# A change to a kernel

A Trainium2 kernel in Tile for eight cores. Each change is traced through the code before it is run; then its result is given, and at the end why.

## The inputs

From the reference program:

~~~python
kernel_name = 'mk_decoder_preln_d1_seqx_r8_5bb291'
~~~

The reference program's inputs, by name, type and shape, before any split over the cores:

~~~text
x: bfloat16 [8, 256, 128]
ctx_1024: bfloat16 [8, 256, 128]
L0_attn_norm_w: bfloat16 [128]
L0_attn_Wq: bfloat16 [128, 1024]
L0_attn_Wkv: bfloat16 [128, 2048]
L0_attn_Wout: bfloat16 [1024, 128]
L0_attn_Wg: bfloat16 [128, 16]
L0_ffn_Wg: bfloat16 [128, 12]
L0_ffn_Wup: bfloat16 [12, 128, 512]
L0_ffn_bup: bfloat16 [12, 512]
L0_ffn_Wdown: bfloat16 [12, 512, 128]
L0_ffn_bdown: bfloat16 [12, 128]
~~~

## The kernel

This version passes the check below.

~~~python
import numpy as np
import ml_dtypes
from concourse import bass, mybir
F32 = mybir.dt.float32
BF16 = mybir.dt.bfloat16
ALU = mybir.AluOpType
ACT = mybir.ActivationFunctionType
AX = mybir.AxisListType
EPS_LN = 1e-5
EPS_RMS = float(np.finfo(np.float32).eps)
NEG = -1e30
def input_shard_spec():
    b = ("core_a", "core_b", "hbm")
    return {"x": (b, None, None), "ctx_1024": (b, None, None)}
def _swap(a):
    return a.reshape(a.shape[:-1] + (a.shape[-1] // 2, 2))[..., ::-1].reshape(a.shape)
def _tables():
    d, half = 8, 4
    base = (np.arange(0, d, 2) + 0.4 * d) / (1.4 * d)
    pos = np.arange(256)
    sc = base[None, :] ** (pos / 512.0)[:, None]
    inv = 1.0 / 10000.0 ** (np.arange(half) / half)
    th = pos[:, None] * inv[None, :]
    gam = 1.0 - np.exp(np.linspace(np.log(1 / 32.0), np.log(1 / 512.0), 16))
    gp = gam[None, :] ** pos[:, None]
    sign = np.tile([-1.0, 1.0], 4)
    def tab(s, g):
        c = np.repeat(np.cos(th) * s, 2, -1)[:, None, :] * g[:, :, None]
        n = (np.repeat(np.sin(th) * s, 2, -1) * sign)[:, None, :] * g[:, :, None]
        return c.reshape(256, 128), n.reshape(256, 128)
    kc, ks = tab(1.0 / sc, 1.0 / gp)
    qc, qs = tab(sc, gp)
    out = [t.reshape(2, 128, 128).transpose(1, 0, 2) for t in (kc, ks, qc, _swap(qs))]
    return np.stack(out, 1)
def _consts():
    i = np.arange(128)
    lo = i % 64
    hi = 64 + i % 64
    ident = np.eye(128)
    mask_r = np.where(i[None, :] <= i[:, None], 0.0, NEG)
    mask_c = mask_r.T
    tri = (i[:, None] <= i[None, :]).astype(np.float64)
    ones = np.ones((128, 128))
    sel = np.zeros((128, 4, 128))
    for h in range(4):
        sel[h, h, :] = -1.0
        sel[64 + h, h, :] = -1.0
    cols = [
        ident,
        ident[lo],
        ident[hi],
        mask_r[lo],
        mask_r[hi][:, 64:128],
        mask_c[lo][:, 0:64],
        mask_c[hi],
        tri,
        ones,
        sel.reshape(128, 512),
    ]
    return np.concatenate(cols, 1).astype(ml_dtypes.bfloat16), _tables().astype(ml_dtypes.bfloat16)
ORDER = """
kp:D:0 q01:P:0 Eq01:A:0 kv0:G:0 kv1:G:0 k01:P:0 q25:P:0 k23:P:0 Ek01:D:0 Ek23:D:0 q67:P:0 k47:P:0 v01:P:0
Eq25:A:0 s00:P:0 Eq67:D:0 Ev01:D:0 zz01:P:0 g:P:0 Ek47:A:0 neg:A:0 Abt:A:0 Ezz01:A:0 s01:P:0 s101:P:0 Ds00:D:0
mt00:P:0 Dg:D:0 Ds01:D:0 Ag:A:0 Dmt00:A:0 s100:P:0 v00:P:0 mt10:P:0 td00:P:0 Ev00:A:0 Dmt10:A:0 wb01:G:0
wa01:D:0 Ds101:D:0 Ds100:D:0 wc01:D:0 Atd00:A:0 zz00:P:0 td10:P:0 Ezz00:A:0 pv00:P:0 mt01:P:0 zz11:P:0
Atd10:A:0 Dmt01:A:0 wa00:D:0 pv10:P:0 v11:P:0 s111:P:0 Ezz11:A:0 Ev11:A:0 Gg:G:0 wg0:G:0 Dpv00:D:0 Dwo:G:0
wb00:G:0 wg1:G:0 wc00:G:0 wg2:G:0 Dpv10:D:0 Ds111:D:0 s110:P:0 ot00:P:0 ot10:P:0 to0:P:0 Eot00:A:0 Eot10:A:0
Ato0:A:0 wa11:G:0 wb11:G:0 Ds110:D:0 ya0:P:0 yb0:P:0 v10:P:0 Dxc0:D:0 Dprod0:D:0 mt11:P:0 td01:P:0 Ev10:A:0
Asq0:A:0 Dmt11:A:0 Grs20:A:0 Atd01:A:0 td11:P:0 to1:P:0 Atd11:A:0 Ato1:A:0 zz10:P:0 pv01:P:0 Dtr0:D:0
Dtr20:D:0 Dtr30:D:0 Dx30:D:0 Gxm0:G:0 Dbn0:D:0 Dag0:D:0 Dve0:D:0 Grs30:G:0 wc11:D:0 Dz30:D:0 z3T0:P:0
Dpv01:D:0 Ezz10:A:0 wb10:G:0 wa10:G:0 wc10:G:0 pv11:P:0 Az30:A:0 Dz3f0:A:0 Atab:A:0 up02:P:0 lg0:P:0 ot01:P:0
Dpv11:D:0 Dra0:D:0 Drb0:D:0 Eot01:A:0 Drc0:D:0 Ath0:A:0 Drd0:D:0 Dre0:D:0 Drf0:D:0 Drg0:D:0 Drh0:D:0 up00:P:0
ot11:P:0 Eot11:A:0 ya1:P:0 yb1:P:0 Dxc1:D:0 Dri0:D:0 Dprod1:D:0 Drj0:D:0 Ag00:A:0 Asq1:A:0 Grs21:G:0 Dtr1:D:0
Dtr21:D:0 Dtr31:D:0 Dx31:D:0 Gxm1:G:0 up01:P:0 Ag01:A:0 up03:P:0 dn00:P:0 Dbn1:D:0 Df00:D:0 Dag1:D:0 Dve1:D:0
up04:P:2 dn01:P:0 Ag02:A:0 Ag03:A:0 Ag04:A:0 dn02:P:0 up05:P:0 Grs31:G:0 Df01:D:0 Dz31:D:0 Df02:D:0 z3T1:P:0
Az31:A:0 Dz3f1:A:0 Ag05:A:0 dn03:P:0 lg1:P:0 Dra1:D:0 Drb1:D:0 Drc1:D:0 Ath1:A:0 Df03:D:0 Gac0:G:0 up11:P:0
up10:P:0 Ag10:A:0 Ag11:A:0 dn04:P:0 up15:P:0 dn05:P:0 up13:P:0 Dre1:D:0 Drd1:D:0 Drf1:D:0 Drg1:D:0 Drh1:D:0
Df04:D:0 Dri1:D:0 Drj1:D:0 Df05:D:0 up12:P:0 Ag13:A:0 Ag12:A:0 dn10:P:0 dn11:P:0 Df10:D:0 Df11:D:0 up14:P:0
dn12:P:0 dn13:P:0 Df12:D:0 Df13:D:0 Ag15:A:0 Ag14:A:0 dn14:P:0 dn15:P:0 Gac1:G:0 Df14:D:0 Df15:D:0
"""
def kernel(tc, ins, outs):
    nc = tc.nc
    x_d, ctx_d = ins["x"], ins["ctx_1024"]
    out_d = outs[0]
    pack_np, tab_np = _consts()
    tab_np = tab_np.reshape(128, 1024)
    cst_np = np.concatenate([tab_np[:, :512], pack_np, tab_np[:, 512:]], 1)
    cst_d = nc.inline_tensor(cst_np, name="ccst")
    id_d = nc.inline_tensor(np.eye(128, dtype=np.float32), name="cident")
    import contextlib
    with contextlib.ExitStack() as st:
        cp = st.enter_context(tc.tile_pool(name="cp", bufs=1))
        wk = st.enter_context(tc.tile_pool(name="wk", bufs=2))
        hp = st.enter_context(tc.tile_pool(name="hp", bufs=6))
        psA = st.enter_context(tc.tile_pool(name="psA", bufs=3, space=bass.MemoryType.PSUM))
        psO = st.enter_context(tc.tile_pool(name="psO", bufs=2, space=bass.MemoryType.PSUM))
        E = mybir.EngineType
        st.enter_context(tc.manual_schedule(engines={E.PE, E.Activation, E.DVE, E.Pool, E.SP}))
        def tl(shape, dt, name, pool=cp):
            return pool.tile(list(shape), dt, name=name)
        x_bf = tl([128, 2, 128], BF16, "x_bf")
        nc.sync.dma_start(out=x_bf[:], in_=x_d[0].rearrange("(t p) d -> p t d", p=128))
        wq = tl([128, 1024], BF16, "wq")
        wkv = tl([128, 2048], BF16, "wkv")
        id32 = tl([128, 128], F32, "id32")
        nc.scalar.dma_start(out=id32[:], in_=id_d[:, :])
        nc.sync.dma_start(out=wq[:, 0:512], in_=ins["L0_attn_Wq"][:, 0:512])
        nw = tl([128, 1], BF16, "nw")
        nc.scalar.dma_start(out=nw[:], in_=ins["L0_attn_norm_w"][:].unsqueeze(1))
        nc.scalar.preload_act_table_set("natural_log_exp_and_others")
        ctx = tl([128, 2, 128], BF16, "ctx")
        nc.scalar.dma_start(out=ctx[:], in_=ctx_d[0].rearrange("(t p) d -> p t d", p=128))
        nc.sync.dma_start(out=wkv[:, 0:512], in_=ins["L0_attn_Wkv"][:, 0:512])
        cst = tl([128, 2560], BF16, "cst")
        nc.scalar.dma_start(out=cst[:, 0:512], in_=cst_d[:, 0:512])
        ktab = cst[:, 0:512].rearrange("p (a t d) -> p a t d", a=2, t=2)
        pack = cst[:, 512:2048]
        qtab = cst[:, 2048:2560].rearrange("p (a t d) -> p a t d", a=2, t=2)
        nc.sync.dma_start(out=wq[:, 512:1024], in_=ins["L0_attn_Wq"][:, 512:1024])
        nc.sync.dma_start(out=cst[:, 512:1408], in_=cst_d[:, 512:1408])
        nc.sync.dma_start(out=wkv[:, 512:1024], in_=ins["L0_attn_Wkv"][:, 512:1024])
        awg = tl([128, 16], BF16, "awg")
        nc.sync.dma_start(out=wkv[:, 1024:2048], in_=ins["L0_attn_Wkv"][:, 1024:2048])
        nc.sync.dma_start(out=cst[:, 1408:2560], in_=cst_d[:, 1408:2560])
        nc.sync.dma_start(out=awg[:], in_=ins["L0_attn_Wg"][:, :])
        fwg = tl([128, 12], BF16, "fwg")
        nc.sync.dma_start(out=fwg[:], in_=ins["L0_ffn_Wg"][:, :])
        w127 = tl([12, 512], BF16, "w127")
        nc.sync.dma_start(out=w127[:], in_=ins["L0_ffn_Wup"][:, 127, :])
        n127 = tl([12, 512], BF16, "n127")
        neg_d = nc.dram_tensor("neg_d", [12, 512], BF16)
        wup = tl([128, 12, 512], BF16, "wup")
        nc.sync.dma_start(out=wup[127:128, :, :], in_=ins["L0_ffn_bup"][:, :].unsqueeze(0))
        def load_up(g):
            es = slice(4 * g, 4 * g + 4)
            for a, b in ((0, 112), (112, 127)):
                nc.sync.dma_start(out=wup[a:b, es, :], in_=ins["L0_ffn_Wup"][es, a:b].rearrange("e d h -> d e h"))
        load_up(0)
        woa = tl([128, 8, 129], BF16, "woa")
        zwarm = tl([128, 512], BF16, "zwarm")
        nc.vector.memset(zwarm[:], 0.0)
        z3t = tl([128, 2, 128], BF16, "z3t")
        nc.gpsimd.memset(z3t[:], 1.0)
        bdn = tl([128, 12, 128], BF16, "bdn")
        nc.gpsimd.memset(bdn[:], 0.0)
        nc.sync.dma_start(out=bdn[0:1], in_=ins["L0_ffn_bdown"][:, :].unsqueeze(0))
        row0 = tl([128, 128], BF16, "row0")
        nc.gpsimd.memset(row0[:], 0.0)
        nc.gpsimd.memset(row0[0:1, :], 1.0)
        wdn = tl([128, 12, 4, 128], BF16, "wdn")
        def load_dn(g):
            es = slice(4 * g, 4 * g + 4)
            nc.sync.dma_start(out=wdn[:, es, :, :], in_=ins["L0_ffn_Wdown"][es].rearrange("e (c p) d -> p e c d", p=128))
        ident = pack[:, 0:128]
        id_a, id_b = pack[:, 128:256], pack[:, 256:384]
        mr_a, mr_b = pack[:, 384:512], pack[:, 512:576]
        mc_a, mc_b = pack[:, 576:640], pack[:, 640:768]
        tri = pack[:, 768:896]
        ones = pack[:, 896:1024]
        sel = pack[:, 1024:1536].rearrange("p (h j) -> p h j", h=4)
        epsc = tl([128, 1], F32, "epsc")
        nc.gpsimd.memset(epsc[:], EPS_LN)
        phalf = tl([128, 1], F32, "phalf")
        nc.gpsimd.memset(phalf[:], -0.5)
        va = tl([128, 2, 16, 65], BF16, "va")
        nc.gpsimd.memset(va[:, :, :, 64:65], 1.0)
        mxs = {}
        for gg in range(2):
            for t in range(2):
                mxs[gg, t] = tl([128, 2, 64], BF16, f"mx{gg}{t}")
                nc.gpsimd.memset(mxs[gg, t][:], 0.0)
        def warm(n):
            wp = psA.tile([128, 2, 512], F32, name="warm", tag="A")
            for i in range(n):
                nc.tensor.matmul(wp[:, i % 2, :], zwarm[:, 0:128], zwarm[:], start=True, stop=True)
        warm(8)
        st6 = tl([128, 2, 6], F32, "st6")
        mv1 = tl([128, 2, 2], F32, "mv1")
        for t in range(2):
            nc.vector.bn_stats(out=st6[:, t, :], in_=x_bf[:, t, :])
        for t in range(2):
            nc.vector.bn_aggr(out=mv1[:, t, :], in_=st6[:, t, :])
        ve1 = tl([128, 2], F32, "ve1")
        nc.vector.tensor_scalar(ve1[:], mv1[:, :, 1], 1.0 + EPS_RMS, EPS_RMS * EPS_LN, ALU.mult, ALU.add)
        rs1 = tl([128, 2], F32, "rs1")
        nc.scalar.activation(rs1[:], ve1[:], ACT.Ln)
        nc.scalar.activation(rs1[:], rs1[:], ACT.Exp, scale=-0.5)
        xm = tl([128, 2, 128], F32, "xm")
        for t in range(2):
            nc.vector.tensor_scalar(xm[:, t, :], x_bf[:, t, :], mv1[:, t, 0:1], None, ALU.subtract)
        nw32 = tl([128, 1], F32, "nw32")
        nc.vector.tensor_copy(nw32[:], nw[:])
        z1 = tl([128, 2, 128], F32, "z1")
        nc.vector.tensor_scalar(z1[:, 0, :], xm[:, 0, :], rs1[:, 0:1], None, ALU.mult)
        nc.scalar.mul(z1[:, 1, :], xm[:, 1, :], rs1[:, 1:2])
        zt = tl([128, 256], BF16, "zt")
        for t in range(2):
            zt_ps = psO.tile([128, 128], F32, name="zt_ps", tag="O")
            nc.tensor.transpose(zt_ps[:], z1[:, t, :], id32[:])
            dst = zt[:, t * 128 : t * 128 + 128]
            if t == 0:
                nc.vector.tensor_scalar(dst, zt_ps[:], nw32[:], None, ALU.mult)
            else:
                nc.scalar.mul(dst, zt_ps[:], nw32[:])
        F = {}
        PS = {}
        def task(f):
            F[f.__name__] = f
            return f
        def put(name, f):
            F[name] = f
        def copy_on(eng, out, in_):
            if eng == "A":
                nc.scalar.copy(out, in_)
            else:
                nc.vector.tensor_copy(out, in_)
        fill = [0]
        def big():
            p = psA.tile([128, 2, 512], F32, name="bigps", tag="A")
            for _ in range(fill[0]):
                nc.tensor.matmul(p[:, 0, :], zwarm[:, 0:128], zwarm[:], start=True, stop=True)
            return p
        def small(shape, dt=F32):
            return psO.tile(list(shape), dt, name="smallps", tag="O")
        qt = tl([128, 8, 256], BF16, "qt")
        kt = tl([128, 8, 256], BF16, "kt")
        def proj_mm(name, w, c0, n, bank):
            def mm(_):
                p = small([128, 2, 256]) if bank == "O" else big()
                v = p[:] if bank == "O" else p[:].rearrange("p b (c n) -> p (b c) n", c=2)
                for c in range(n):
                    cc = c0 + c
                    nc.tensor.matmul(v[:, c, :], w[:, cc * 128 : cc * 128 + 128], zt[:], start=True, stop=True)
                PS[name] = v[:, 0:n, :]
            put(name, mm)
            dst = qt if w is wq else kt
            put("E" + name, lambda eng: copy_on(eng, dst[:, c0 : c0 + n, :], PS[name]))
        proj_mm("q01", wq, 0, 2, "O")
        proj_mm("k01", wkv, 0, 2, "O")
        proj_mm("k23", wkv, 2, 2, "A")
        proj_mm("q25", wq, 2, 4, "A")
        proj_mm("q67", wq, 6, 2, "O")
        proj_mm("k47", wkv, 4, 4, "A")
        def v_stage(t, hf):
            name = f"v{t}{hf}"
            def mm(_):
                p = small([128, 8, 64])
                nc.tensor.matmul(
                    p[:], zt[:, t * 128 : t * 128 + 128], wkv[:, 1024 + hf * 512 : 1536 + hf * 512], start=True, stop=True
                )
                PS[name] = p
            put(name, mm)
            put("E" + name, lambda eng: copy_on(eng, va[:, t, hf * 8 : hf * 8 + 8, 0:64], PS[name][:]))
        for t in range(2):
            for hf in range(2):
                v_stage(t, hf)
        ga = tl([128, 2, 16], F32, "ga")
        gc = tl([128, 2, 16], F32, "gc")
        @task
        def g(_):
            p = small([128, 2, 16])
            for t in range(2):
                nc.tensor.matmul(p[:, t, :], zt[:, t * 128 : t * 128 + 128], awg[:], start=True, stop=True)
            PS["g"] = p
        put("Dg", lambda _: nc.vector.tensor_scalar(gc[:], PS["g"][:], -80.0, None, ALU.max))
        put("Ag", lambda _: nc.scalar.activation(ga[:], gc[:], ACT.Exp, scale=-1.0))
        put("Gg", lambda e: (nc.vector if e == "D" else nc.gpsimd).tensor_scalar(ga[:], ga[:], 1.0, None, ALU.add))
        kp = tl([128, 2, 128], BF16, "kp")
        kp2 = tl([128, 2, 128], BF16, "kp2")
        kv = [tl([128, 16, 8, 8], BF16, f"kv{t}") for t in range(2)]
        zz = {}
        wr = {}
        for t in range(2):
            for hf in range(2):
                zz[t, hf] = tl([128, 512], BF16, f"zz{t}{hf}")
                wr[t, hf] = tl([128, 8, 8, 8], BF16, f"wr{t}{hf}")
        wr2 = {}
        @task
        def kp_(e):
            V = nc.vector if e == "D" else nc.gpsimd
            V.tensor_tensor(kp[:], ctx[:], ktab[:, 0], ALU.mult)
            for t in range(2):
                V.tensor_tensor(
                    kp2[:, t].rearrange("p (c two) -> p c two", two=2),
                    ctx[:, t].rearrange("p (c two) -> p c two", two=2)[:, :, ::-1],
                    ktab[:, 1, t].rearrange("p (c two) -> p c two", two=2),
                    ALU.mult,
                )
            V.tensor_tensor(kp[:], kp[:], kp2[:], ALU.add)
        put("kp", kp_)
        def eng_of(e):
            return nc.vector if e == "D" else nc.gpsimd
        def kv_stage(t):
            put(
                f"kv{t}",
                lambda e: eng_of(e).tensor_tensor(
                    kv[t][:],
                    ctx[:, t].rearrange("p (h e) -> p h e", e=8).unsqueeze(3).to_broadcast([128, 16, 8, 8]),
                    kp[:, t].rearrange("p (h d) -> p h d", d=8).unsqueeze(2).to_broadcast([128, 16, 8, 8]),
                    ALU.mult,
                ),
            )
        def zz_stage(t, hf):
            def mm(_):
                p = small([128, 512])
                sl = lambda tt: kv[tt][:].rearrange("p h e d -> p (h e d)")[:, hf * 512 : hf * 512 + 512]
                if t == 1:
                    nc.tensor.matmul(p[:], ones, sl(0), start=True, stop=False)
                nc.tensor.matmul(p[:], tri, sl(t), start=(t == 0), stop=True)
                PS["zz", t, hf] = p
            put(f"zz{t}{hf}", mm)
            put(f"Ezz{t}{hf}", lambda e: copy_on(e, zz[t, hf][:], PS["zz", t, hf][:]))
            h0 = 8 * hf
            def wa(e):
                z4 = zz[t, hf][:].rearrange("p (h e d) -> p h e d", h=8, e=8)
                qc = qtab[:, 0, t].rearrange("p (h d) -> p h d", d=8)[:, h0 : h0 + 8]
                eng_of(e).tensor_tensor(wr[t, hf][:], z4, qc.unsqueeze(2).to_broadcast([128, 8, 8, 8]), ALU.mult)
            def wb(e):
                w2 = tl([128, 8, 8, 8], BF16, "wr2", wk)
                wr2[t, hf] = w2
                for par in range(2):
                    z4s = zz[t, hf][:].rearrange("p (h e dd two) -> p h e dd two", h=8, e=8, two=2)[:, :, :, :, 1 - par]
                    qs = qtab[:, 1, t].rearrange("p (h dd two) -> p h dd two", dd=4, two=2)[:, h0 : h0 + 8, :, par]
                    eng_of(e).tensor_tensor(
                        w2[:].rearrange("p h e (dd two) -> p h e dd two", two=2)[:, :, :, :, par],
                        z4s,
                        qs.unsqueeze(2).to_broadcast([128, 8, 8, 4]),
                        ALU.mult,
                    )
            put(f"wa{t}{hf}", wa)
            put(f"wb{t}{hf}", wb)
            put(
                f"wc{t}{hf}",
                lambda e: eng_of(e).tensor_tensor(wr[t, hf][:], wr[t, hf][:], wr2[t, hf][:], ALU.add),
            )
        for t in range(2):
            kv_stage(t)
            for hf in range(2):
                zz_stage(t, hf)
        def neg(e):
            if e == "A":
                nc.scalar.mul(n127[:], w127[:], -1.0)
            else:
                nc.vector.tensor_scalar(n127[:], w127[:], -1.0, None, ALU.mult)
            nc.sync.dma_start(out=neg_d[:, :], in_=n127[:])
            nc.sync.dma_start(out=woa[:, :, 0:128], in_=ins["L0_attn_Wout"].rearrange("(c p) d -> p c d", p=128))
            load_up(1)
            load_up(2)
            load_dn(0)
        def wg_stage(g):
            es = slice(4 * g, 4 * g + 4)
            def wg(_):
                nc.gpsimd.dma_start(
                    out=wup[0:127, es, :],
                    in_=neg_d[es, :].unsqueeze(0).to_broadcast([127, 4, 512]),
                    accum_op=ALU.add,
                )
                if g == 2:
                    nc.gpsimd.memset(wdn[:, 4:12, 0, 0:1], 0.0)
                    load_dn(1)
                    load_dn(2)
            put(f"wg{g}", wg)
        put("neg", neg)
        for g in range(3):
            wg_stage(g)
            put(f"xg{g}", lambda _: None)
        put("negd", lambda _: None)
        def dwo(e):
            wm = tl([128, 8], F32, "wm")
            if e == "D":
                nc.vector.tensor_reduce(wm[:], woa[:, :, 0:128], AX.X, ALU.add)
                nc.vector.tensor_scalar(woa[:, :, 128], wm[:], 1.0 / 128, None, ALU.mult)
                return
            tree = tl([128, 8, 64], F32, "wtree")
            nc.gpsimd.tensor_tensor(tree[:], woa[:, :, 0:64], woa[:, :, 64:128], ALU.add)
            for n in (32, 16, 8, 4, 2):
                nc.gpsimd.tensor_tensor(tree[:, :, 0:n], tree[:, :, 0:n], tree[:, :, n : 2 * n], ALU.add)
            nc.gpsimd.tensor_tensor(wm[:], tree[:, :, 0], tree[:, :, 1], ALU.add)
            nc.gpsimd.tensor_scalar(woa[:, :, 128], wm[:], 1.0 / 128, None, ALU.mult)
        put("Dwo", dwo)
        fwg32 = tl([128, 12], F32, "fwg32")
        put("Abt", lambda _: nc.scalar.copy(fwg32[:], fwg[:]))
        put("Atab", lambda _: nc.scalar.preload_act_table(ACT.Gelu))
        ot = {(gg, t): tl([128, 4, 128], BF16, f"ot{gg}{t}") for gg in range(2) for t in range(2)}
        def rows(par):
            return slice(par * 64, par * 64 + 64)
        def q_of(h, t):
            return qt[rows(h % 2), h // 2, t * 128 : t * 128 + 128]
        def k_of(h, t):
            return kt[rows(h % 2), h // 2, t * 128 : t * 128 + 128]
        def mask_rows(dst, par):
            r = rows(par)
            nc.tensor.matmul(dst, id_a[r], mr_a[r], start=True, stop=False)
            nc.tensor.matmul(dst[:, 64:128], id_b[r], mr_b[r], start=False, stop=False)
        def mask_cols(dst, par):
            r = rows(par)
            nc.tensor.matmul(dst[:, 0:64], id_a[r], mc_a[r], start=False, stop=False)
            nc.tensor.matmul(dst, id_b[r], mc_b[r], start=False, stop=False)
        def s_stages(gg):
            def s0(_):
                p = big()[:].rearrange("p b (i n) -> p b i n", i=4)
                for i in range(4):
                    for par in range(2):
                        mask_rows(p[:, par, i, :], par)
                    for par in range(2):
                        h = 8 * gg + 2 * i + par
                        nc.tensor.matmul(p[:, par, i, :], q_of(h, 0), k_of(h, 0), start=False, stop=True)
                PS["s0", gg] = p
            put(f"s0{gg}", s0)
            put(
                f"Ds0{gg}",
                lambda _: nc.vector.tensor_reduce(mxs[gg, 0][:, :, 0:4], PS["s0", gg], AX.X, ALU.max),
            )
            def s1_stage(a):
                def s1(_):
                    p = big()[:].rearrange("p b (i n) -> p b i n", i=2)
                    for i2 in range(2):
                        for par in range(2):
                            mask_rows(p[:, par, i2, 128:256], par)
                        for par in range(2):
                            h = 8 * gg + 4 * a + 2 * i2 + par
                            nc.tensor.matmul(p[:, par, i2, 128:256], q_of(h, 1), k_of(h, 1), start=False, stop=True)
                        for par in range(2):
                            h = 8 * gg + 4 * a + 2 * i2 + par
                            nc.tensor.matmul(p[:, par, i2, 0:128], q_of(h, 1), k_of(h, 0), start=True, stop=True)
                    PS["s1", gg, a] = p
                put(f"s1{gg}{a}", s1)
                put(
                    f"Ds1{gg}{a}",
                    lambda _: nc.vector.tensor_reduce(mxs[gg, 1][:, :, 2 * a : 2 * a + 2], PS["s1", gg, a], AX.X, ALU.max),
                )
            s1_stage(0)
            s1_stage(1)
        mts = {}
        pd = {}
        po = {}
        ons = {}
        def t_stages(gg, t):
            def mt(_):
                p = small([128, 128])
                nc.tensor.matmul(p[:], mxs[gg, t][:].rearrange("p a c -> p (a c)"), ident, start=True, stop=True)
                PS["mt", gg, t] = p
            def dmt(e):
                mts[gg, t] = tl([128, 128], BF16, f"mt{gg}{t}")
                copy_on(e, mts[gg, t][:], PS["mt", gg, t][:])
            def td(_):
                m = mts[gg, t]
                p = big()[:].rearrange("p b (i n) -> p b i n", i=4)
                for i in range(4):
                    for par in range(2):
                        nc.tensor.matmul(p[:, par, i, :], sel[rows(par), i, :], m[rows(par), :], start=True, stop=False)
                    for par in range(2):
                        mask_cols(p[:, par, i, :], par)
                    for par in range(2):
                        h = 8 * gg + 2 * i + par
                        nc.tensor.matmul(p[:, par, i, :], k_of(h, t), q_of(h, t), start=False, stop=True)
                PS["td", gg, t] = p
            def atd(_):
                pd[gg, t] = tl([128, 2, 4, 128], BF16, f"pd{gg}{t}")
                nc.scalar.activation(pd[gg, t][:], PS["td", gg, t], ACT.Exp, scale=0.125)
            put(f"mt{gg}{t}", mt)
            put(f"Dmt{gg}{t}", dmt)
            put(f"td{gg}{t}", td)
            put(f"Atd{gg}{t}", atd)
            if t == 1:
                def to(_):
                    m = mts[gg, 1]
                    p = big()[:].rearrange("p b (i n) -> p b i n", i=4)
                    for i in range(4):
                        for par in range(2):
                            nc.tensor.matmul(p[:, par, i, :], sel[rows(par), i, :], m[rows(par), :], start=True, stop=False)
                        for par in range(2):
                            h = 8 * gg + 2 * i + par
                            nc.tensor.matmul(p[:, par, i, :], k_of(h, 0), q_of(h, 1), start=False, stop=True)
                    PS["to", gg] = p
                def ato(_):
                    po[gg] = tl([128, 2, 4, 128], BF16, f"po{gg}")
                    nc.scalar.activation(po[gg][:], PS["to", gg], ACT.Exp, scale=0.125)
                put(f"to{gg}", to)
                put(f"Ato{gg}", ato)
            def pv(_):
                o = big()
                o5 = o[:, :, 0:260].rearrange("p b (i d) -> p b i d", d=65)
                for b in range(2):
                    for i in range(4):
                        h = 8 * gg + 4 * b + i
                        par, i2 = i % 2, 2 * b + i // 2
                        if t == 1:
                            nc.tensor.matmul(o5[:, b, i, :], po[gg][:, par, i2, :], va[:, 0, h, :], start=True, stop=False)
                        nc.tensor.matmul(o5[:, b, i, :], pd[gg, t][:, par, i2, :], va[:, t, h, :], start=(t == 0), stop=True)
                PS["pv", gg, t] = o5
            def dpv(_):
                o5 = PS["pv", gg, t]
                gr = tl([128, 2, 4], F32, "gr", wk)
                nc.vector.tensor_tensor(
                    gr[:], o5[:, :, :, 64], ga[:, t, 8 * gg : 8 * gg + 8].rearrange("p (b i) -> p b i", b=2), ALU.mult
                )
                nc.vector.reciprocal(gr[:], gr[:])
                on = tl([128, 2, 4, 64], BF16, "on", wk)
                nc.vector.tensor_tensor(on[:], o5[:, :, :, 0:64], gr[:].unsqueeze(3).to_broadcast([128, 2, 4, 64]), ALU.mult)
                ons[gg, t] = on
            def ott(_):
                p = small([128, 4, 128], BF16)
                for c in range(4):
                    nc.tensor.transpose(
                        p[:, c, :], ons[gg, t][:].rearrange("p b i d -> p (b i d)")[:, c * 128 : c * 128 + 128], ident
                    )
                PS["ot", gg, t] = p
            put(f"pv{gg}{t}", pv)
            put(f"Dpv{gg}{t}", dpv)
            put(f"ot{gg}{t}", ott)
            put(f"Eot{gg}{t}", lambda e: copy_on(e, ot[gg, t][:], PS["ot", gg, t][:]))
        for gg in range(2):
            s_stages(gg)
            for t in range(2):
                t_stages(gg, t)
        mean2 = tl([128, 2], F32, "mean2")
        cw = tl([128, 2, 12], F32, "cw")
        def chain(t):
            xc = tl([128, 128], BF16, f"xc{t}")
            sq = tl([128, 128], BF16, f"sq{t}")
            ss = tl([128, 1], F32, f"ss{t}")
            ve2 = tl([128, 1], F32, f"ve2{t}")
            rs2 = tl([128, 1], F32, f"rs2{t}")
            pr = tl([128, 16, 8, 8], BF16, f"pr{t}")
            pr4 = tl([128, 128, 4], BF16, f"pr4{t}")
            pr2 = tl([128, 128, 2], BF16, f"pr2{t}")
            ro = tl([128, 128], F32, f"ro{t}")
            x3 = tl([128, 128], F32, f"x3{t}")
            st3 = tl([128, 6], F32, f"st3{t}")
            mv3 = tl([128, 2], F32, f"mv3{t}")
            ve3 = tl([128, 1], F32, f"ve3{t}")
            rs3 = tl([128, 1], F32, f"rs3{t}")
            z3 = tl([128, 128], F32, f"z3{t}")
            z3f = tl([128, 128], F32, f"z3f{t}")
            lg = tl([128, 12], F32, f"lg{t}")
            v8 = tl([128, 8], F32, f"v8{t}")
            th = tl([128, 12], F32, f"th{t}")
            lm = tl([128, 12], F32, f"lm{t}")
            den = tl([128, 12], F32, f"den{t}")
            sm = tl([128, 1], F32, f"sm{t}")
            p8 = pr[:].rearrange("p h e d -> p (h e) d")
            V = nc.vector
            def y_half(gg):
                if gg == 0:
                    PS["y", t] = small([128, 129])
                for c in range(4 * gg, 4 * gg + 4):
                    nc.tensor.matmul(PS["y", t][:], ot[gg, t][:, c % 4, :], woa[:, c, :], start=(c == 0), stop=(c == 7))
            def dxc(_):
                p = PS["y", t]
                V.scalar_tensor_tensor(xc[:], p[:, 0:128], p[:, 128:129], xm[:, t], ALU.subtract, ALU.add)
                V.tensor_tensor(mean2[:, t : t + 1], p[:, 128:129], mv1[:, t, 0:1], ALU.add)
            def asq(_):
                nc.scalar.activation(sq[:], xc[:], ACT.Square, scale=128.0**-0.5, accum_out=ss[:])
            def grs2(e):
                if e == "A":
                    nc.scalar.activation(rs2[:], ss[:], ACT.Ln, bias=epsc[:])
                    nc.scalar.activation(rs2[:], rs2[:], ACT.Exp, scale=-0.5)
                    return
                nc.gpsimd.tensor_scalar(ve2[:], ss[:], EPS_LN, None, ALU.add)
                nc.gpsimd.tensor_tensor(rs2[:], ve2[:], phalf[:], ALU.pow)
            def dprod(_):
                for hf in range(2):
                    V.tensor_tensor(
                        pr[:, 8 * hf : 8 * hf + 8],
                        xc[:, 64 * hf : 64 * hf + 64].rearrange("p (h d) -> p h d", d=8).unsqueeze(2).to_broadcast([128, 8, 8, 8]),
                        wr[t, hf][:],
                        ALU.mult,
                    )
            def z3T(_):
                p = small([128, 128])
                nc.tensor.transpose(p[:], z3[:], id32[:])
                PS["z3", t] = p
            def lgm(_):
                p = small([128, 12])
                nc.tensor.matmul(p[:], z3f[:], fwg32[:], start=True, stop=True)
                PS["lg", t] = p
            def drd(_):
                V.memset(v8[:, 3:8], 3e38)
                V.match_replace(out=lm[:], in_to_replace=v8[:], in_values=lg[:], imm_value=-3e38)
            for n, f in dict(
                ya=lambda _: y_half(0),
                yb=lambda _: y_half(1),
                Dxc=dxc,
                Asq=asq,
                Grs2=grs2,
                Dprod=dprod,
                Dtr=lambda _: V.tensor_tensor(pr4[:], p8[:, :, 0:4], p8[:, :, 4:8], ALU.add),
                Dtr2=lambda _: V.tensor_tensor(pr2[:], pr4[:, :, 0:2], pr4[:, :, 2:4], ALU.add),
                Dtr3=lambda _: V.tensor_tensor(ro[:], pr2[:, :, 0], pr2[:, :, 1], ALU.add),
                Dx3=lambda _: V.scalar_tensor_tensor(x3[:], ro[:], rs2[:], xc[:], ALU.mult, ALU.add),
                Dbn=lambda _: V.bn_stats(out=st3[:], in_=x3[:]),
                Dag=lambda _: V.bn_aggr(out=mv3[:], in_=st3[:]),
                Dve=lambda _: V.tensor_scalar(ve3[:], mv3[:, 1:2], EPS_LN, None, ALU.add),
                Grs3=lambda _: nc.gpsimd.tensor_tensor(rs3[:], ve3[:], phalf[:], ALU.pow),
                Dz3=lambda _: V.tensor_scalar(z3[:], x3[:], mv3[:, 0:1], rs3[:], ALU.subtract, ALU.mult),
                z3T=z3T,
                Az3=lambda _: nc.scalar.copy(z3t[0:127, t], PS["z3", t][0:127]),
                Dz3f=lambda e: copy_on(e, z3f[:], PS["z3", t][:]),
                lg=lgm,
                Dra=lambda _: V.tensor_copy(lg[:], PS["lg", t][:]),
                Drb=lambda _: V.max(v8[:], lg[:]),
                Drc=lambda _: V.tensor_scalar(th[:], lg[:], v8[:, 0:1], None, ALU.subtract),
                Ath=lambda _: nc.scalar.activation(th[:], th[:], ACT.Tanh, scale=0.5),
                Drd=drd,
                Dre=lambda _: V.tensor_scalar(den[:], th[:], -1.0, 1.0, ALU.mult, ALU.add),
                Drf=lambda _: V.reciprocal(den[:], den[:]),
                Drg=lambda _: V.scalar_tensor_tensor(th[:], th[:], 1.0, den[:], ALU.add, ALU.mult),
                Drh=lambda _: V.scalar_tensor_tensor(lm[:], lm[:], -3e38, th[:], ALU.is_equal, ALU.mult, accum_out=sm[:]),
                Dri=lambda _: V.reciprocal(sm[:], sm[:]),
                Drj=lambda _: V.tensor_scalar(cw[:, t], lm[:], sm[:], None, ALU.mult),
                Gxm=lambda e: eng_of(e).tensor_scalar(acc[:, t, 0], x3[:], mean2[:, t : t + 1], None, ALU.add),
            ).items():
                put(f"{n}{t}", f)
        acc = tl([128, 2, 2, 128], F32, "acc")
        accs = tl([128, 2, 128], F32, "accs")
        mines = [tl([128, 128], BF16, f"mine{t}") for t in range(2)]
        everys = [[tl([32 // n, 8, 512], BF16, f"every{n}{i}") for i in range(n)] for n in (1, 2)]
        def ffn(t, p):
            def up(_):
                u = big()[:].rearrange("p b (c n) -> p b c n", c=4)
                for b in range(2):
                    e = 2 * p + b
                    for c in range(4):
                        nc.tensor.matmul(u[:, b, c, :], wup[:, e, c * 128 : c * 128 + 128], z3t[:, t], start=True, stop=True)
                PS["u", t, p] = u
            def gelu(_):
                hg = hp.tile([128, 2, 4, 128], BF16, name="hg")
                nc.scalar.activation(hg[:], PS["u", t, p], ACT.Gelu)
                PS["h", t, p] = hg
            def dn(_):
                hg = PS["h", t, p]
                d = small([128, 2, 128])
                for b in range(2):
                    e = 2 * p + b
                    nc.tensor.matmul(d[:, b, :], row0[:], bdn[:, e, :], start=True, stop=False)
                    for c in range(4):
                        nc.tensor.matmul(d[:, b, :], hg[:, b, c, :], wdn[:, e, c, :], start=False, stop=(c == 3))
                PS["d", t, p] = d
            def fin(_):
                d = PS["d", t, p]
                for b in range(2):
                    e = 2 * p + b
                    sc = cw[:, t, e : e + 1]
                    if p == 0 and b == 1:
                        nc.vector.tensor_scalar(acc[:, t, 1], d[:, b], sc, None, ALU.mult)
                        continue
                    if p >= 4:
                        dst, prev = (mines[t][:] if p == 5 and b == 1 else accs[:, t]), accs[:, t]
                    else:
                        dst, prev = acc[:, t, b], acc[:, t, b]
                    nc.vector.scalar_tensor_tensor(dst, d[:, b], sc, prev, ALU.mult, ALU.add)
                if p == 5:
                    send(t)
            put(f"up{t}{p}", up)
            put(f"Ag{t}{p}", gelu)
            put(f"dn{t}{p}", dn)
            put(f"Df{t}{p}", fin)
            if p == 3:
                put(f"Gac{t}", lambda _: nc.gpsimd.tensor_tensor(accs[:, t], acc[:, t, 0], acc[:, t, 1], ALU.add))
        def send(t):
            evs = everys[t]
            n = len(evs)
            w = 128 // n
            with tc.collective(replica_groups=[list(range(8))], shared_outs=[e[:] for e in evs], sems=n) as cc:
                for i in range(n):
                    cc.remote_dma_broadcast_einops(
                        evs[i][:],
                        mines[t][w * i : w * i + w],
                        remote_sem=cc.sems[i],
                        repeat="R (q four) f -> S q R (four f)",
                        sizes={"four": 4},
                    )
                for i in range(n):
                    cc.wait_inc(cc.sems[i], 16, acquire=[evs[i][:]])
            for i in range(n):
                nc.sync.dma_start(
                    out=out_d[:, t * 128 + w * i : t * 128 + w * i + w, :].rearrange("r (q four) d -> q r (four d)", four=4),
                    in_=evs[i][:],
                )
        for t in range(2):
            chain(t)
            for p in range(6):
                ffn(t, p)
        for step in ORDER.split():
            name, eng, n = step.split(":")
            fill[0] = int(n)
            F[name](eng)
~~~

## The check

Each version is built for the chip and then run in the instruction-level simulator with its race detector on. The run must end, and the outputs must be finite and agree with the reference within bounds. A version can fail by a data race, a semaphore race, a deadlock, NaN or inf, wrong values, a read of memory that it has not written, or a refusal by the build. The simulator fills memory that was never written with NaN and refuses most reads of bytes that still belong to an earlier tile. Tile gives a tile its slot at its first write; tiles of one tag take their slots in the order in which the code first writes them, while other ready work may be reordered; a deadlock over slots is found when the kernel is built.

## Change 1, to the kernel above

~~~diff
--- before.py
+++ after.py
@@ -59,24 +59,24 @@
     ]
     return np.concatenate(cols, 1).astype(ml_dtypes.bfloat16), _tables().astype(ml_dtypes.bfloat16)
 ORDER = """
-kp:D:0 q01:P:0 Eq01:A:0 kv0:G:0 kv1:G:0 k01:P:0 q25:P:0 k23:P:0 Ek01:D:0 Ek23:D:0 q67:P:0 k47:P:0 v01:P:0
-Eq25:A:0 s00:P:0 Eq67:D:0 Ev01:D:0 zz01:P:0 g:P:0 Ek47:A:0 neg:A:0 Abt:A:0 Ezz01:A:0 s01:P:0 s101:P:0 Ds00:D:0
-mt00:P:0 Dg:D:0 Ds01:D:0 Ag:A:0 Dmt00:A:0 s100:P:0 v00:P:0 mt10:P:0 td00:P:0 Ev00:A:0 Dmt10:A:0 wb01:G:0
-wa01:D:0 Ds101:D:0 Ds100:D:0 wc01:D:0 Atd00:A:0 zz00:P:0 td10:P:0 Ezz00:A:0 pv00:P:0 mt01:P:0 zz11:P:0
-Atd10:A:0 Dmt01:A:0 wa00:D:0 pv10:P:0 v11:P:0 s111:P:0 Ezz11:A:0 Ev11:A:0 Gg:G:0 wg0:G:0 Dpv00:D:0 Dwo:G:0
-wb00:G:0 wg1:G:0 wc00:G:0 wg2:G:0 Dpv10:D:0 Ds111:D:0 s110:P:0 ot00:P:0 ot10:P:0 to0:P:0 Eot00:A:0 Eot10:A:0
-Ato0:A:0 wa11:G:0 wb11:G:0 Ds110:D:0 ya0:P:0 yb0:P:0 v10:P:0 Dxc0:D:0 Dprod0:D:0 mt11:P:0 td01:P:0 Ev10:A:0
-Asq0:A:0 Dmt11:A:0 Grs20:A:0 Atd01:A:0 td11:P:0 to1:P:0 Atd11:A:0 Ato1:A:0 zz10:P:0 pv01:P:0 Dtr0:D:0
-Dtr20:D:0 Dtr30:D:0 Dx30:D:0 Gxm0:G:0 Dbn0:D:0 Dag0:D:0 Dve0:D:0 Grs30:G:0 wc11:D:0 Dz30:D:0 z3T0:P:0
-Dpv01:D:0 Ezz10:A:0 wb10:G:0 wa10:G:0 wc10:G:0 pv11:P:0 Az30:A:0 Dz3f0:A:0 Atab:A:0 up02:P:0 lg0:P:0 ot01:P:0
-Dpv11:D:0 Dra0:D:0 Drb0:D:0 Eot01:A:0 Drc0:D:0 Ath0:A:0 Drd0:D:0 Dre0:D:0 Drf0:D:0 Drg0:D:0 Drh0:D:0 up00:P:0
-ot11:P:0 Eot11:A:0 ya1:P:0 yb1:P:0 Dxc1:D:0 Dri0:D:0 Dprod1:D:0 Drj0:D:0 Ag00:A:0 Asq1:A:0 Grs21:G:0 Dtr1:D:0
-Dtr21:D:0 Dtr31:D:0 Dx31:D:0 Gxm1:G:0 up01:P:0 Ag01:A:0 up03:P:0 dn00:P:0 Dbn1:D:0 Df00:D:0 Dag1:D:0 Dve1:D:0
-up04:P:2 dn01:P:0 Ag02:A:0 Ag03:A:0 Ag04:A:0 dn02:P:0 up05:P:0 Grs31:G:0 Df01:D:0 Dz31:D:0 Df02:D:0 z3T1:P:0
-Az31:A:0 Dz3f1:A:0 Ag05:A:0 dn03:P:0 lg1:P:0 Dra1:D:0 Drb1:D:0 Drc1:D:0 Ath1:A:0 Df03:D:0 Gac0:G:0 up11:P:0
-up10:P:0 Ag10:A:0 Ag11:A:0 dn04:P:0 up15:P:0 dn05:P:0 up13:P:0 Dre1:D:0 Drd1:D:0 Drf1:D:0 Drg1:D:0 Drh1:D:0
-Df04:D:0 Dri1:D:0 Drj1:D:0 Df05:D:0 up12:P:0 Ag13:A:0 Ag12:A:0 dn10:P:0 dn11:P:0 Df10:D:0 Df11:D:0 up14:P:0
-dn12:P:0 dn13:P:0 Df12:D:0 Df13:D:0 Ag15:A:0 Ag14:A:0 dn14:P:0 dn15:P:0 Gac1:G:0 Df14:D:0 Df15:D:0
+kp:D:0 k01:P:0 Ek01:A:0 kv0:G:0 q01:P:0 k23:P:0 Ek23:A:0 q25:P:0 Eq01:D:0 Eq25:A:0 kv1:G:0 q67:P:0 k47:P:0
+v00:P:0 s100:P:0 s00:P:0 Ev00:D:0 Eq67:A:0 Ek47:A:0 zz01:P:0 zz00:P:0 Ezz01:A:0 Ezz00:A:0 Ds100:D:0 Ds00:D:0
+s01:P:0 g:P:0 Dg:D:0 Ds01:D:0 s110:P:0 mt00:P:0 v01:P:0 Ag:A:0 Dmt00:A:0 Ev01:A:0 s101:P:0 Ds110:D:0 Ds101:D:0
+Dwo:D:0 v11:P:0 mt10:P:0 td00:P:0 Ev11:A:0 Dmt10:A:0 td10:P:0 v10:P:0 Abt:A:0 Atd00:A:0 pv00:P:1 Atd10:A:0
+zz11:P:0 Ev10:A:0 Ezz11:A:0 pv10:P:0 zz10:P:0 wb01:G:0 wa01:G:0 wb00:G:0 Gg:G:0 wc01:G:0 wa00:G:0 wc00:G:0
+mt01:P:0 s111:P:0 Dpv00:D:0 Dpv10:D:0 neg:A:0 wa11:G:0 wb11:G:0 wg0:G:0 wg1:G:0 Dmt01:A:0 Ezz10:A:0 ot00:P:0
+ot10:P:0 Eot00:A:0 Eot10:A:0 to0:P:0 Ds111:D:0 ya0:P:0 mt11:P:0 yb0:P:0 Dmt11:D:0 Dxc0:D:0 Dprod0:D:0 Dtr0:D:0
+Ato0:A:0 Asq0:A:0 td01:P:0 Atd01:A:0 to1:P:0 td11:P:0 Ato1:A:0 Grs20:G:0 Atd11:A:0 Atab:A:0 pv01:P:0 Dtr20:D:0
+Dtr30:D:0 Dx30:D:0 Dbn0:D:0 Dag0:D:0 Dve0:D:0 wc11:G:0 Grs30:G:0 wg2:G:0 wa10:G:0 wb10:G:0 wc10:G:0 Dpv01:D:0
+Dz30:D:0 pv11:P:2 ot01:P:0 z3T0:P:0 Dpv11:D:0 Eot01:A:0 Az30:A:0 Dz3f0:A:0 ot11:P:0 lg0:P:0 Eot11:A:0 up00:P:0
+ya1:P:0 yb1:P:0 Dra0:D:0 Drb0:D:0 Drc0:D:0 Drd0:D:0 Ath0:A:0 Dre0:D:0 Dxc1:D:0 Drf0:D:0 Dprod1:D:0 Ag00:A:0
+Asq1:A:0 Drg0:D:0 Dtr1:D:0 Drh0:D:0 Dtr21:D:0 Dri0:D:0 Gxm0:G:0 Grs21:G:0 up01:P:0 up02:P:0 dn00:P:0 up03:P:0
+Ag01:A:0 Dtr31:D:0 Drj0:D:0 Dx31:D:0 Df00:D:0 Dbn1:D:0 dn01:P:0 up04:P:1 Ag02:A:0 Ag03:A:0 dn02:P:0 Df01:D:0
+Dag1:D:0 Dve1:D:0 Df02:D:0 Grs31:G:0 Dz31:D:0 dn03:P:0 Df03:D:0 up05:P:0 z3T1:P:0 Ag04:A:0 dn04:P:0 Az31:A:0
+Dz3f1:A:0 Ag05:A:0 lg1:P:0 Gac0:G:0 up10:P:0 Dra1:D:0 Gxm1:D:0 Drb1:D:0 Drc1:D:0 Df04:D:0 Drd1:D:0 dn05:P:0
+up11:P:0 Df05:D:0 Ath1:A:0 Ag10:A:0 Dre1:D:0 Drf1:D:0 Drg1:D:0 Drh1:D:0 up13:P:0 Ag11:A:0 up12:P:0 dn10:P:0
+dn11:P:0 Ag12:A:0 up14:P:0 Dri1:D:0 Drj1:D:0 Df10:D:0 Df11:D:0 dn12:P:0 Df12:D:0 Ag13:A:0 dn13:P:0 Df13:D:0
+up15:P:0 Ag14:A:0 dn14:P:0 Gac1:G:0 Df14:D:0 Ag15:A:0 dn15:P:0 Df15:D:0
 """
 def kernel(tc, ins, outs):
     nc = tc.nc
~~~

### Trace

1. The diff has one hunk. It replaces the `ORDER` string and leaves every task body alone. The change alters the per-engine order on PE, Activation, DVE and Pool, the order of first writes under tags "A" (psA, 3 slots), "O" (psO, 2 slots), "wr2", "gr", "on" (2 each) and "hg" (6), and the order in which DMAs inside tasks are created. Some engines also change: `Ek01`, `Ek23`, `Eq67`, `Ev01` D to A, `Eq01`, `Ev00` A to D, `Dwo` G to D, `Dmt11` A to D, `Gxm1` G to D, `Grs20` A to G, several `w*` D to G. Fills move to `pv00:P:1`, `pv11:P:2`, `up04:P:1`.

2. Head of the order: does each score matmul have its q and k chunks in SBUF? `s100` is gg=0, a=0, so h=0..3, chunks h//2 = 0,1. They come from `Ek01:A` and `Eq01:D`, both earlier. `s00` uses chunks 0..3, adding `Ek23:A` and `Eq25:A`, both earlier. `s01` and `s110` use chunks 4..7 and 4..5, from `Eq25`, `Eq67`, `Ek47`, all listed before `s01`. These reads follow their writers.

3. Do the psO slots cycle? After the two `zt_ps` tiles the sequence is k01, q01, q67, v00, zz01, zz00, g, mt00, v01, v11, mt10, v10, zz11, zz10, mt01, ot00. Each takes a slot that an earlier tile has freed.
   - q67 needs `Ek01`, v00 needs `Eq01`, zz01 needs `Eq67`, zz00 needs `Ev00`, g needs `Ezz01`, mt00 needs `Ezz00`, v01 needs `Dg`, v11 needs `Dmt00`, mt10 needs `Ev01`, v10 needs `Ev11`, zz11 needs `Dmt10`, zz10 needs `Ev10`, mt01 needs `Ezz11`, ot00 needs `Dmt01`.
   - Each releasing step precedes the acquiring one in the list. Since each engine follows the list, no cycle forms here.

4. Do the psA slots cycle? Sequence: warm, k23, q25, k47, s100, s00, s01, s110, s101, td00, td10, pv00, pv10, s111, to0. k47 takes warm's slot, s100 needs `Ek23`, s00 `Eq25`, s01 `Ek47`, s110 `Ds100`, s101 `Ds00`, td00 `Ds01`, td10 `Ds110`, pv00 `Ds101`, pv10 `Atd00`, s111 `Atd10`, to0 `Dpv00`. Each is listed earlier. The fill matmul of `pv00:P:1` writes p[:, 0, :] with start=True, and the first real matmul there also starts, so the filler's sums are replaced where o5 is read.

5. `Dwo:D` opens the fourth line of the new order, right after `Ds101:D`. What does it read?
   - Its D branch: `nc.vector.tensor_reduce(wm[:], woa[:, :, 0:128], AX.X, ALU.add)`, then `nc.vector.tensor_scalar(woa[:, :, 128], wm[:], 1.0 / 128, None, ALU.mult)`.
   - Who fills woa columns 0..127? The tile is declared as `woa = tl([128, 8, 129], BF16, "woa")` with no memset. A search of the printed code finds one load: `nc.sync.dma_start(out=woa[:, :, 0:128], in_=ins["L0_attn_Wout"]...)`, and it stands inside `def neg(e)`.
   - Where does `neg` run? In the new order, `neg:A` is on the sixth line, after `Dpv10:D`. No earlier `neg` token exists; `negd` is a no-op and is not in the list.
   - In the old order `neg:A` was on line two and `Dwo:G` on line four, so the load was traced first. The move reversed this pair.

6. Could some dependency still make the reduce wait for the load? The code emits the reduce first, so the load is a later write over bytes already read. The edge is write-after-read: the load waits for the reduce, not the other way round. Nothing in the printed code creates a reverse edge. Hence the reduce reads 8 x 128 bf16 per partition that no instruction has written at that point.

7. Consequence down the line: `wm` is garbage or NaN, and column 128 is written from it. The later load covers only columns 0..127, so it does not mend column 128. `y_half` uses `woa[:, c, :]` with all 129 columns; `Dxc` subtracts p[:, 128:129] and `mean2` takes it too. NaN would reach every output, if the run got so far. The first symptom is the read at the reduce.

8. The other tasks that hang on `neg`: `wg0` and `wg1` stand after `neg:A` on line six, `wg2` on line eight. `wg0` reads `neg_d`, whose store is created in `neg`. `load_up(1)` and `load_up(2)` are created there too, before `wg1` and `wg2`. `up00` follows all three. `load_dn(1)` and `load_dn(2)` are in `wg2`, ahead of `dn02`. `ya0` comes after `neg`, so columns 0..127 are loaded for it. This group is in order; only `Dwo` is on the wrong side.

9. Gates and retention: `Ag` follows `Dg`, and `Gg` precedes `Dpv00`, so ga is 1+exp before its read. wr2 order is wb01, wb00, wb11, wb10; wb11 needs `wc01` and wb10 needs `wc00`, both earlier on G. `Dprod0` needs `wc00` and `wc01`; `Dprod1` needs `wc11` and `wc10`; all precede it. No fault there.

10. Tail: `Drd0` now runs before `Ath0`; it writes v8[:, 3:8] and lm, while `Ath0` touches th, so they are disjoint. `Drj0` precedes `Df00`, `Gxm0` precedes `Df00`, `Gac0` precedes `Df04`, `Gxm1:D` precedes `Df10`, `Drj1` precedes `Df10`, `Gac1` precedes `Df14`. psO near the end: z3T1 needs `Df02`, dn04 `Df03`, lg1 `Az31` and `Dz3f1`, dn05 `Dra1`'s read of lg1, dn10 `Df04`, dn11 `Df05`; all listed earlier.
    - `Dmt11:D` copies PSUM to SBUF on VectorE, and VectorE may read PSUM by the Trainium skill's PSUM page. `Gxm1:D` works on SBUF fp32. Both are legal.

11. Weighing: slots cycle and the other moved pairs keep writer before reader. One fault is certain on every schedule: the `Dwo` reduce reads woa before its only load, which sits in the later `neg`. The forecast is a failure by a read of never-written memory. NaN in outputs is the same fault seen later; a refusal by the builder over a tile read before any write is possible, but the printed lines do not show one.

Verdict before the run: it reads memory that it has not written, or goes out of bounds (chance of passing: 3 in 100).

### Result

The version read memory that it had not written, or went out of bounds.

~~~text
concourse.bass_interp.WorkerFailure: Worker process crashed during simulation: 1 (exit code 1), 2 (exit code 1), 3 (exit code 1), 4 (exit code 1), 5 (exit code 1), 6 (exit code 1), 7 (exit code 1), 8 (exit code 1)
Worker 1 raised RuntimeError: Attempt to read data for sbuf tensor woa_142 (id: 18) accessed memory that's uninitialized
(The other workers' errors are in this exception's `raised`, and on stderr.)
~~~

## Trying a fix

Step 5 of the trace already found this: the tensor `woa_142` in the message is `woa`, which `Dwo:D` reduces before `neg:A` creates its only load. A repair can put `Dwo` after `neg` and before `ya0`; moving the one token keeps the new place of `neg`.

~~~diff
--- before.py
+++ after.py
@@ -63,8 +63,8 @@
 v00:P:0 s100:P:0 s00:P:0 Ev00:D:0 Eq67:A:0 Ek47:A:0 zz01:P:0 zz00:P:0 Ezz01:A:0 Ezz00:A:0 Ds100:D:0 Ds00:D:0
 s01:P:0 g:P:0 Dg:D:0 Ds01:D:0 s110:P:0 mt00:P:0 v01:P:0 Ag:A:0 Dmt00:A:0 Ev01:A:0 s101:P:0 Ds110:D:0 Ds101:D:0
-Dwo:D:0 v11:P:0 mt10:P:0 td00:P:0 Ev11:A:0 Dmt10:A:0 td10:P:0 v10:P:0 Abt:A:0 Atd00:A:0 pv00:P:1 Atd10:A:0
+v11:P:0 mt10:P:0 td00:P:0 Ev11:A:0 Dmt10:A:0 td10:P:0 v10:P:0 Abt:A:0 Atd00:A:0 pv00:P:1 Atd10:A:0
 zz11:P:0 Ev10:A:0 Ezz11:A:0 pv10:P:0 zz10:P:0 wb01:G:0 wa01:G:0 wb00:G:0 Gg:G:0 wc01:G:0 wa00:G:0 wc00:G:0
 mt01:P:0 s111:P:0 Dpv00:D:0 Dpv10:D:0 neg:A:0 wa11:G:0 wb11:G:0 wg0:G:0 wg1:G:0 Dmt01:A:0 Ezz10:A:0 ot00:P:0
-ot10:P:0 Eot00:A:0 Eot10:A:0 to0:P:0 Ds111:D:0 ya0:P:0 mt11:P:0 yb0:P:0 Dmt11:D:0 Dxc0:D:0 Dprod0:D:0 Dtr0:D:0
+ot10:P:0 Eot00:A:0 Eot10:A:0 to0:P:0 Ds111:D:0 Dwo:D:0 ya0:P:0 mt11:P:0 yb0:P:0 Dmt11:D:0 Dxc0:D:0 Dprod0:D:0 Dtr0:D:0
 Ato0:A:0 Asq0:A:0 td01:P:0 Atd01:A:0 to1:P:0 td11:P:0 Ato1:A:0 Grs20:G:0 Atd11:A:0 Atab:A:0 pv01:P:0 Dtr20:D:0
 Dtr30:D:0 Dx30:D:0 Dbn0:D:0 Dag0:D:0 Dve0:D:0 wc11:G:0 Grs30:G:0 wg2:G:0 wa10:G:0 wb10:G:0 wc10:G:0 Dpv01:D:0
~~~

`Dwo` now waits for the `woa` load, and `ya0` reads column 128 after it. VectorE waits there on the SP queue, whose `neg_d` store waits for `neg` on Activation; nothing ahead of those needs a later VectorE step, so no cycle forms. The psO and psA sequences are unchanged. The remaining risk is a fault in the rest of the new order that the early crash hid; a recount of slots and writers finds none. Chance of passing: 91 in 100.

The patched version passed the check.

The pass confirms that `Dwo` after `neg` and before `ya0` closes the read, and that nothing hidden behind it fails the check; the patched version was not run on a chip. The patch cures the fault. It gives up the early place of `Dwo:D` and keeps its move to VectorE and the later `neg`. The order rule does not fix which side moves: the `woa` load, alone or with `neg`, could instead be issued ahead of `Dwo:D`. That was not tried.

## Why change 1 failed

Dependencies follow the order in which the loop over `ORDER` issues the tasks, so a load issued after a read never holds that read back. The first kernel was protected by order alone: `neg:A` stood before `Dwo:G`. A chip would be harmed too (not run): column 128 would be computed from leftover bytes, and the later load does not touch it.

The trace in hindsight. Step 5 decided it, and step 6 rightly adds that the load then waits for the reduce.

Two line counts are false. Step 5 says "`Dwo:G` on line four"; in the first kernel's `ORDER` it is on the fifth line. Step 8 says "`wg2` on line eight"; it is on the ninth. Neither alters an order conclusion. Step 1 also claims too much: the first writes under "wr2" (`wb01`, `wb00`, `wb11`, `wb10`) and under "gr" and "on" (`Dpv00`, `Dpv10`, `Dpv01`, `Dpv11`) come in the same order in both lists, and so do the tasks that create DMAs (`neg`, `wg0`, `wg1`, `wg2`, `Df05`, `Df15`).

Step 3 follows psO only to `ot00` and step 10 resumes at `z3T1`, step 4 follows psA only to `to0`, and no step walks the tags `gr`, `on` and `hg`, so step 11's "slots cycle" is broader than the work. The pass of the patched version, with the same slot sequences, bears that conclusion out. The failing run settles step 11's doubt about a builder refusal, since it reached simulation. Neither run settles the values that step 7 predicts.

To carry over. When a change reorders a list of tasks, find the task that issues each buffer's load and check that it still comes before every task that reads the buffer, including loads hidden in a task named for something else.
